# A change to a kernel

A Trainium2 kernel in raw Bass. Each change is traced through the code before it is run; then its result is given, and at the end why.

## The inputs

The reference program's inputs, by name, type and shape:

~~~text
L0_attn_x: float16 [4, 512, 512]
L0_attn_Wq: float16 [512, 512]
L0_attn_Wk: float16 [512, 128]
L0_attn_Wv: float16 [512, 128]
L0_attn_Wo: float16 [512, 512]
L0_ffn_SU_ug: float32 [512]
L0_ffn_SU_dp: float32 [2048]
L0_ffn_Wscale_ug: float32 [4096]
L0_ffn_Wscale_dp: float32 [512]
L0_ffn_W_up: float32 [2048, 512]
L0_ffn_W_gate: float32 [2048, 512]
L0_ffn_W_down: float32 [512, 2048]
L1_attn_Wq: float32 [384, 512]
L1_attn_Wk: float32 [384, 512]
L1_attn_Wv: float32 [384, 512]
L1_attn_Wo: float32 [512, 384]
L1_attn_Wb: float32 [6, 512]
L1_attn_Wa: float32 [6, 512]
L1_attn_Wg: float32 [384, 512]
L1_attn_conv_q: float32 [384, 4]
L1_attn_conv_k: float32 [384, 4]
L1_attn_conv_v: float32 [384, 4]
L1_attn_o_norm_w: float32 [64]
L1_attn_A_log: float32 [6]
L1_attn_dt_bias: float32 [6]
L1_ffn_up_weight: float32 [2048, 512]
L1_ffn_down_weight: float32 [512, 2048]
L1_ffn_up_scale: float32 [2048]
L1_ffn_down_scale: float32 [512]
L1_ffn_output_scale: float32 [1]
~~~

## The kernel

This version passes the check below. Parts that the changes do not touch are left out, as marked.

~~~python
import concourse.bass as bass
from concourse import mybir
from contextlib import ExitStack
F32 = mybir.dt.float32
F16 = mybir.dt.float16
I32 = mybir.dt.int32
ALU = mybir.AluOpType
ACT = mybir.ActivationFunctionType
AX = mybir.AxisListType
P = 128
B, T, D = 4, 512, 512
KT = D // P
TT = T // P
NT = B * TT
NH, NKV = 32, 8
G = NH // NKV
DH = D // NH
VW = 2 * DH
SC = G * TT
INTER = 2048
FT = INTER // P
UG = 2 * FT
# ... lines 23 to 28 stand in the diff
        def sb(name, shape, dt):
            return ctx.enter_context(nc.sbuf_tensor(name, shape, dt))
# ... lines 31 to 43 stand in the diff
        ug_lo = sb("ug_lo", [P, KT, 2 * INTER], F16)
        dn = sb("dn", [P, FT, D], F32)
        su_raw = sb("su_raw", [P, KT], F32)
        sud = sb("sud", [P, FT], F32)
        sudn = sb("sudn", [P, FT], F32)
        wsc = sb("wsc", [P, UG], F32)
        wsd = sb("wsd", [P, D], F32)
# ... lines 51 to 53 left out
        invp = sb("invp", [P, 1 + NCH], F32)
        sun = sb("sun", [P, KT], F32)
        suc = sb("suc", [P, 2, KT], F32)
# ... lines 57 to 63 stand in the diff
        rs = sb("rs", [P, NT], F32)
        h = sb("h", [P, FT, T], F32)
        hflat = h[:, :, :].rearrange("p a b -> p (a b)")
# ... lines 67 to 115 stand in the diff
            sp.dma_start(ident[:, :], d["ident16"]).then_inc(S["const_in"], 16)
            sp.dma_start(had[:, :], d["had"]).then_inc(S["const_in"], 16)
            sp.dma_start(onecol[:, :], d["onecol"]).then_inc(S["const_in"], 16)
            sp.dma_start(su_raw[:, :], d["su_ug"]).then_inc(S["scal_in"], 16)
            sp.dma_start(sud[:, :], d["su_dp"]).then_inc(S["scal_in"], 16)
            sp.dma_start(wsc[:, :], d["wscale_ug"]).then_inc(S["scal_in"], 16)
            sp.dma_start(wsd[:, :], d["wscale_dp"].partition_broadcast(P)).then_inc(S["scal_in"], 16)
            def load_down():
                sp.wait_ge(S["xnT_ps"], NT)
                sp.dma_start(dn[:, :, :], d["down"]).then_inc(S["dn_in"], 16)
            for c in range(NCH):
                if c == 4:
                    load_down()
                if c >= 2:
# ... lines 130 to 170 stand in the diff
                v.bn_stats(st[:, tt, :], x16[:, tt, :]).then_inc(S["stats"], 1)
            for tt in range(NT):
                v.wait_ge(S["stats"], tt + 1)
# ... lines 174 to 177 left out
            for tt in range(NT):
                v.tensor_scalar(xn[:, tt, :], x16[:, tt, :], mv[:, tt, 0:1], rs[:, tt:tt + 1],
                                ALU.subtract, ALU.mult).then_inc(S["xn_ready"], 1)
            v.wait_ge(S["scal_in"], 16 * 4)
# ... lines 182 to 194 left out
            v.tensor_scalar(sudn[:, :], sud[:, :], float(INTER) ** -0.5, None, ALU.mult).then_inc(S["sc_ready"], 1)
# ... lines 196 to 203 left out
            for c in range(NCH):
# ... lines 205 to 230 left out
                v.tensor_scalar(usc[:, 4 * c:4 * c + 4], usc[:, 4 * c:4 * c + 4], powr[:, 0:1],
                                None, ALU.mult).then_inc(S["sc_ready"], 1)
            low_halves(NCH - 1)
            v.wait_ge(S["sc_ready"], 2 * NCH + 1)
            v.tensor_scalar(gsc[:, :], usc[:, FT:UG], 0.5, None, ALU.mult).then_inc(S["sc_ready"], 1)
            v.scalar_tensor_tensor(hsc[:, :], usc[:, 0:FT], 0.5, usc[:, FT:UG], ALU.mult, ALU.mult).then_inc(S["sc_ready"], 1)
            v.wait_ge(S["dn_in"], 16)
            v.wait_ge(S["xnT_ps"], NT)
            v.wait_ge(S["ug_ps"], KT * NCH)
            src, dst = dn, h
            for lv in range(3):
                a = src[:, :, :].rearrange("p (a s c) n -> p a s (c n)", s=2, c=1 << lv)
                o = dst[:, :, :].rearrange("p (a s c) n -> p a s (c n)", s=2, c=1 << lv)
                if lv:
                    v.wait_ge(S["dbf"], 2 * lv)
                v.tensor_tensor(o[:, :, 0, :], a[:, :, 0, :], a[:, :, 1, :], ALU.add).then_inc(S["dbf"], 1)
                v.tensor_tensor(o[:, :, 1, :], a[:, :, 0, :], a[:, :, 1, :], ALU.subtract).then_inc(S["dbf"], 1)
                src, dst = dst, src
            v.wait_ge(S["dbf"], 6)
            for i in range(0, FT // 2, 2):
# ... lines 251 to 361 stand in the diff
                for kt in range(KT):
                    n = b * KT + kt
                    a.wait_ge(S["xnT_ps"], n + 1)
                    a.activation(xnT[:, kt, b * T:(b + 1) * T], bank[4 + n % 4][:, :].bitcast(F16)[:, 0:T],
                                 ACT.Copy).then_inc(S["xnT_ready"], 1)
            for c in range(NCH):
                a.wait_ge(S["suc_ready"], c + 1)
                for kt in range(KT):
                    n = KT * c + kt
                    a.wait_ge(S["ug_ps"], n + 1)
                    a.activation(ug_hi[:, kt, c * 512:(c + 1) * 512], bank[n % 4][:, :], ACT.Copy,
                                 scale=suc[:, c % 2, kt:kt + 1]).then_inc(S["ug_hi_ready"], 1)
            a.wait_ge(S["sc_ready"], 1)
            for n in range(FT):
                q, r = divmod(n, 4)
                ft = 2 * q + r % 2 + (FT // 2) * (r // 2)
# ... lines 378 to 429 stand in the diff
                for kt in range(KT):
                    n = b * KT + kt
                    if n >= 4:
                        pe.wait_ge(S["xnT_ready"], n - 3)
                    bk = bank[4 + n % 4][:, :].bitcast(F16)
                    for tt in range(TT):
                        mm = pe.transpose(bk[:, tt * P:(tt + 1) * P], xn[:, b * TT + tt, kt * P:(kt + 1) * P], ident[:, :])
                    mm.then_inc(S["xnT_ps"], 1)
            for c in range(NCH):
                pe.wait_ge(S["bf2"], 2 * (c + 1))
                for kt in range(KT):
# ... lines 441 to 443 left out
                    pe.matmul(bank[n % 4][:, :], had[:, :], bout[:, kt, :], start=True, stop=True).then_inc(S["ug_ps"], 1)
            pe.wait_ge(S["xnT_ready"], NT)
            for n in range(FT):
                q, r = divmod(n, 4)
                ft = 2 * q + r % 2 + (FT // 2) * (r // 2)
                pe.wait_ge(S["dbf"], 6 + 2 * q + 1 + r // 2)
                if n >= 4:
                    pe.wait_ge(S["dn_ready"], n - 3)
                pe.matmul(bank[4 + n % 4][:, :], had[:, :], dn[:, ft, :], start=True, stop=True).then_inc(S["dn_ps"], 1)
# ... lines 453 to 610 stand in the diff
MT = KW // P
NM = 3 * MT
# ... lines 613 to 625 left out
HT = 2048 // P
# ... lines 627 to 630 left out
    for tt in range(TT):
# ... lines 632 to 635 left out
    for tt in range(TT + 1):
# ... lines 637 to 655 left out
def layer1(nc, d, x1_dram, lt_dram, s_dram, t_dram, out_dram):
# ... lines 657 to 659 left out
    with ctx:
        def sb(name, shape, dt=F32):
            return ctx.enter_context(nc.sbuf_tensor(name, shape, dt))
# ... lines 663 to 669 left out
        ident, upto, after, ones = (cmat[:, i, :] for i in range(4))
# ... lines 671 to 677 left out
        up = sb("up", [P, KT, 2048], F16)
        down = sb("down", [P, HT, D], F16)
# ... lines 680 to 691 left out
        un = sb("un", [P, 1])
# ... lines 693 to 725 left out
        fd, th, sqf, ba = ca, ct, yT[:, 0, :], yT[0:2 * LH, 1, :]
# ... lines 727 to 753 left out
        S = {n: sem("l1_" + n) for n in sum(OWN.values(), []) + [
            "const", "w_in0", "w_in1", "wo_in", "up_in0", "up_in1", "dn_in0", "dn_in1",
            "turns", "m_h", "m_r", "m_a", "m_p", "un_r", "w1h_r", "w1l_r", "up_r", "down_r",
            "pads", "usn_r", "dsc_r", "negA_r", "onw_r"]}
        def settle(eng):
            eng.sem_inc(S["turns"], 1)
        def start(eng, who):
            for n in OWN[who]:
                eng.sem_inc(S[n], ONE + (3 if n in ("v_took", "a_took") else 0))
# ... lines 763 to 1158 left out
                    v.scalar_tensor_tensor(fd[:, :], take("wo", tt)[:, :], 0.5, th[:, :], ALU.mult, ALU.mult).then_inc(S["v_took"], 1)
# ... lines 1160 to 1287 left out
        def _(pe):
# ... lines 1289 to 1300 left out
            with pe.Fori(0, B) as b:
# ... lines 1302 to 1525 left out
                for i in range(NV - VI["wo", TT - 1] - 1):
                    pe.transpose(vfill("spare", i)[0:2, 0:P], hsel[:, :], ident).then_inc(S["v_full"], 1)
def host_layout(i):
    import numpy as np
    c = np.ascontiguousarray
    def rows(a):
        return a.reshape(-1, P, a.shape[-1]).transpose(1, 0, 2)
    def cols(a):
        return c(a.reshape(-1, P).T)
# ... lines 1535 to 1548 stand in the diff
    ug = np.concatenate([a["L0_ffn_W_up"], a["L0_ffn_W_gate"]], 0).T
    o["ug"] = c(rows(ug).reshape(P, KT, NCH, 512).transpose(2, 0, 1, 3))
    o["down"] = c(rows(a["L0_ffn_W_down"].T))
# ... lines 1552 to 1555 left out
    w1 = np.concatenate([a[n] for n in ("L1_attn_Wq", "L1_attn_Wk", "L1_attn_Wv", "L1_attn_Wg", "L1_attn_Wb", "L1_attn_Wa")], 0)
# ... lines 1557 to 1583 left out
def kernel(**inputs):
# ... lines 1585 to 1592 left out
    x1 = nc.dram_tensor("x1_scratch", (B + 1, TT, P, D), F32, kind="Internal").ap()
# ... lines 1594 to 1600 left out
~~~

## The check

Each version is built for the chip and then run in the instruction-level simulator with its race detector on. The run must end, and the outputs must be finite and agree with the reference within bounds. A version can fail by a data race, a semaphore race, a deadlock, NaN or inf, wrong values, a read of memory that it has not written, or a refusal by the build. The simulator fills memory that was never written with NaN and refuses most reads of bytes that still belong to an earlier tile.

## Change 1, to the kernel above

~~~diff
--- before.py
+++ after.py
@@ -23,6 +23,37 @@
 NCH = UG // 4
 ONE = 1
 RAISE = 16.0
+NU = B * NKV
+STEPS = SC // 2
+BSTEPS = NKV * STEPS
+LAG = 9
+SLOTS = 4
+OT = KT + 1
+FFN_STEP = 32
+DOWN_END = (8, 16, 24, 32)
+OUT_STEP = (17, 19, 28, 35)
+Q_STEP, V_STEP, K_STEP = 5, 43, 49
+TEND = B * BSTEPS + OUT_STEP[-1] + 4
+def gb_gate(b, ft):
+    return b * (2 * FT + TT) + 2 * ft
+def gb_down(n):
+    b, tt = divmod(n, TT)
+    return gb_gate(b, FT) + tt
+def misc_order():
+    order = [("k", 0), ("q", 0), ("v", 0)]
+    for t in range(TEND):
+        b, m = t // BSTEPS, t % BSTEPS
+        if t % STEPS == 0 and 0 < t <= NU * STEPS:
+            order.append(("mT", t // STEPS - 1))
+        if t % 16 == Q_STEP and t // 16 + 1 < NU // 2:
+            order.append(("q", t // 16 + 1))
+        if m == V_STEP and b + 1 < B:
+            order.append(("v", b + 1))
+        if m == K_STEP and b + 1 < B:
+            order.append(("k", b + 1))
+        if b and m in OUT_STEP:
+            order.append(("wo", (b - 1) * TT + OUT_STEP.index(m)))
+    return {k: n for n, k in enumerate(order)}
 def layer0(nc, d, x1_dram):
     ctx = ExitStack()
     with ctx:
@@ -31,13 +62,13 @@
         def sem(name):
             return ctx.enter_context(nc.semaphore(name))
         bank = [ctx.enter_context(nc.psum_tensor(f"bank{i}", [P, 512], F32)) for i in range(8)]
-        SA, SB, OB, GB = bank[0:2], bank[2:4], bank[4], bank[5:8]
+        SA, SB, OB, GB, MISC = bank[0:2], bank[2:4], bank[4], bank[5:7], bank[7]
         ident = sb("ident", [P, P], F16)
         onecol = sb("onecol", [P, 1], F32)
         epscol = sb("epscol", [P, 1], F32)
         had = sb("had", [P, P], F32)
-        wq = sb("wq", [P, KT, NKV, P], F16)
-        wk = sb("wk", [P, KT, NKV, P], F16)
+        wq = sb("wq", [P, KT, NH * DH], F16)
+        wk = sb("wk", [P, KT, NKV * DH], F16)
         wv = sb("wv", [P, KT, NKV * DH], F16)
         wo = sb("wo", [P, KT, D], F16)
         ug_hi = sb("ug_hi", [P, KT, 2 * INTER], F16)
@@ -57,7 +88,7 @@
         usc = sb("usc", [P, UG], F32)
         gsc = sb("gsc", [P, FT], F32)
         hsc = sb("hsc", [P, FT], F32)
-        xnT = sb("xnT", [P, KT, (B + 1) * T], F16)
+        xnT = sb("xnT", [P, KT, B * T], F16)
         st = sb("st", [P, NT, 6], F32)
         mv = sb("mv", [P, NT, 2], F32)
         sd = sb("sd", [P, NT], F32)
@@ -67,49 +98,37 @@
         wbuf = [hflat[:, i * 2048:(i + 1) * 2048].rearrange("p (k n) -> p k n", k=KT) for i in range(2)]
         bfly = hflat[:, 4096:6144].rearrange("p (k n) -> p k n", k=KT)
         bout = hflat[:, 6144:8192].rearrange("p (k n) -> p k n", k=KT)
-        q16 = sb("q16", [P, T], F16)
-        kA = sb("kA", [P, T], F16)
-        qB = sb("qB", [P, T], F16)
-        kB = sb("kB", [P, T], F16)
-        mS = sb("mS", [P, TT, P], F16)
+        qs = sb("qs", [P, SLOTS, T], F16)
+        ks = sb("ks", [P, SLOTS, T], F16)
+        qst = sb("qst", [P, 2, T], F16)
+        kst = sb("kst", [P, T], F16)
+        qB = sb("qB", [P, 2, T], F16)
+        mS = sb("mS", [P, 2, TT, P], F16)
         probs = sb("probs", [P, 2 * G, T], F16)
-        vaug = sb("vaug", [P, TT, NKV, VW], F16)
+        vaug = sb("vaug", [P, 2, TT, NKV, VW], F16)
         rl = sb("rl", [P, SC], F32)
-        oT = sb("oT", [P, KT, T], F16)
+        oblk = sb("oblk", [P, SC, 32], F32)
+        otok = sb("otok", [P, SC, 32], F16)
+        oT = sb("oT", [P, OT, T], F16)
         tg = sb("tg", [P, T], F32)
-        gs = sb("gs", [P, T], F32)
         fd = sb("fd", [P, 2, D], F32)
         th = sb("th", [P, 2, D], F32)
         xres = sb("xres", [P, 2, D], F16)
         x1 = th
-        oblk = fd[:, 0, :].rearrange("p (c d) -> p c d", d=32)
-        otok = fd[:, 1, 0:T // 2].bitcast(F16).rearrange("p (c d) -> p c d", d=32)
         dflat = dn[:, :, :].rearrange("p a b -> p (a b)").bitcast(F16).rearrange("p (i t n) -> p i t n", i=2, t=NT)
         x16, xn = dflat[:, 0], dflat[:, 1]
         S = {n: sem(n) for n in (
-            "turns", "x_in0", "x_in1", "x_in2", "x_in3", "const_in", "w_in0", "w_in1", "dn_in", "proj_in", "scal_in",
+            "x_in0", "x_in1", "x_in2", "x_in3", "const_in", "w_in0", "w_in1", "dn_in", "proj_in", "scal_in",
             "stats", "mvr", "sd_ready", "rs_ready", "xn_ready", "xnT_ps", "xnT_ready",
             "amax_ready", "amax_all", "pow_a", "pow_b", "suc_ready", "bf1", "bf2", "ug_ps", "ug_hi_ready", "ug_lo_ready",
-            "sc_ready", "dbf", "dn_ps", "dn_ready", "init",
-            "q_ps", "k_ps", "q_ready", "k_ready", "sa_ps", "max_done", "mT_ps", "qka_ready",
-            "sb_ps", "p_ready", "pv_done", "o_free", "rl_ready", "o_done", "v_ps", "v_ready",
-            "gate_ps", "tanh_ready", "gs_done", "up_ps", "h_ready",
-            "oT_ready", "down_ps", "fd_done", "th_ready", "g2_done", "wo_ps", "y_done", "x1_ready", "x1_out0", "x1_out1", "xres_in0", "xres_in1", "spare_in")}
-        def settle(eng):
-            eng.sem_inc(S["turns"], 1)
-        OWN0 = {
-            "pe": ["sa_ps", "sb_ps", "mT_ps"],
-            "act": [],
-            "dve": ["qka_ready", "h_ready", "gs_done", "fd_done", "x1_ready", "y_done", "o_free", "o_done", "oT_ready"],
-            "sp": ["x1_out0", "x1_out1"],
-        }
-        def start(eng, who):
-            for n in OWN0[who]:
-                eng.sem_inc(S[n], ONE)
+            "sc_ready", "dbf", "dn_ps", "dn_ready", "init", "slots_set", "heads_in0", "heads_in1", "heads_in2", "heads_in3",
+            "sa_ps", "max_done", "sb_ps", "p_ready", "pv_done", "o_free", "rl_ready", "o_done", "oT_ready",
+            "mb_full", "mb_took", "gb_full", "gb_took", "tanh_ready", "th_ready", "g2_done",
+            "x1_ready", "x1_out0", "x1_out1", "xres_in0", "xres_in1", "spare_in")}
+        MB = misc_order()
         block = ctx.enter_context(nc.Block())
         @block.sync
         def _(sp):
-            start(sp, "sp")
             for b in range(B):
                 sp.dma_start(x16[:, b * TT:(b + 1) * TT, :],
                              d["x"][b].rearrange("(t p) n -> p t n", p=P)).then_inc(S[f"x_in{b}"], 16)
@@ -130,41 +149,55 @@
                     sp.wait_ge(S["bf1"], (c - 1) * 2)
                     sp.wait_ge(S["amax_ready"], c)
                 sp.dma_start(wbuf[c % 2], d["ug"][c]).then_inc(S[f"w_in{c % 2}"], 16)
-            sp.dma_start(wq[:, :, :, :], d["wq"]).then_inc(S["proj_in"], 16)
-            sp.dma_start(wk[:, :, :, :], d["wk"]).then_inc(S["proj_in"], 16)
+            sp.dma_start(wq[:, :, :], d["wq"]).then_inc(S["proj_in"], 16)
+            sp.dma_start(wk[:, :, :], d["wk"]).then_inc(S["proj_in"], 16)
             sp.dma_start(wv[:, :, :], d["wv"]).then_inc(S["proj_in"], 16)
             sp.dma_start(wo[:, :, :], d["wo"]).then_inc(S["proj_in"], 16)
             sp.dma_start(x1_dram[B].rearrange("t p n -> (t p) n"), d["ug"][0].rearrange("p k n -> (p k) n")).then_inc(S["spare_in"], 16)
-            with sp.Fori(0, B) as b:
-                for tt in range(TT):
-                    sp.wait_ge(S["x1_ready"], (b * TT + tt - 1 if tt >= 2 else b * TT) + ONE)
-                    settle(sp)
+            def load_heads(u):
+                b, g, slot = u // NKV, u % NKV, u % SLOTS
+                sp.wait_ge(S["mb_took"], MB["q", u // 2] + 1)
+                sp.wait_ge(S["mb_took"], MB["k", b] + 1)
+                if u < SLOTS:
+                    sp.wait_ge(S["slots_set"], 2)
+                else:
+                    sp.wait_ge(S["sb_ps"], (u - SLOTS + 1) * SC)
+                for j in range(G):
+                    r = 64 * (u % 2) + DH * j
+                    sp.dma_start(qs[32 * j:32 * j + DH, slot, :], qst[r:r + DH, u // 2 % 2, :]).then_inc(S[f"heads_in{slot}"], 16)
+                    sp.dma_start(ks[32 * j:32 * j + DH, slot, :], kst[DH * g:DH * g + DH, :]).then_inc(S[f"heads_in{slot}"], 16)
+            load_heads(0)
+            load_heads(1)
+            for t in range(TEND):
+                b, m = t // BSTEPS - 1, t % BSTEPS
+                if t % STEPS == STEPS - 2 and 1 < t // STEPS + 2 < NU:
+                    load_heads(t // STEPS + 2)
+                if b >= 0 and m in OUT_STEP:
+                    tt = OUT_STEP.index(m)
+                    n = b * TT + tt
+                    if n >= 2:
+                        sp.wait_ge(S["x1_ready"], n - 1)
                     sp.dma_start(xres[:, tt % 2, :], d["x"][b, tt * P:(tt + 1) * P, :]).then_inc(S[f"xres_in{tt % 2}"], 16)
-                    if tt == 0:
-                        continue
-                    sp.wait_ge(S["x1_ready"], b * TT + tt + ONE)
-                    settle(sp)
-                    sp.dma_start(x1_dram[b, tt - 1], x1[:, (tt - 1) % 2, :]).then_inc(S[f"x1_out{(tt - 1) % 2}"], 16)
-                sp.wait_ge(S["x1_ready"], b * TT + TT + ONE)
-                settle(sp)
-                sp.dma_start(x1_dram[b, TT - 1], x1[:, 1, :]).then_inc(S["x1_out1"], 16)
-            sp.wait_ge(S["x1_out0"], 16 * NT // 2 + ONE)
-            sp.wait_ge(S["x1_out1"], 16 * NT // 2 + ONE)
+                if b >= 0 and m - 3 in OUT_STEP:
+                    tt = OUT_STEP.index(m - 3)
+                    n = b * TT + tt
+                    sp.wait_ge(S["x1_ready"], n + 1)
+                    sp.dma_start(x1_dram[b, tt], x1[:, tt % 2, :]).then_inc(S[f"x1_out{tt % 2}"], 16)
+            sp.wait_ge(S["x1_out0"], 16 * NT // 2)
+            sp.wait_ge(S["x1_out1"], 16 * NT // 2)
             sp.wait_ge(S["spare_in"], 16)
         @block.gpsimd
         def _(pool):
-            pool.memset(mS[:, :, :], 0.0).then_inc(S["init"], 1)
-            pool.memset(vaug[:, :, :, :], 1.0).then_inc(S["init"], 1)
+            pool.memset(mS[:, :, :, :], 0.0).then_inc(S["init"], 1)
+            pool.memset(vaug[:, :, :, :, :], 1.0).then_inc(S["init"], 1)
             pool.memset(epscol[:, :], 1e-5).then_inc(S["init"], 1)
-            for kt in range(KT):
-                pool.memset(xnT[:, kt, B * T:], 0.0).then_inc(S["init"], 1)
+            pool.memset(qs[:, :, :], 0.0).then_inc(S["slots_set"], 1)
             for c in range(1 + NCH):
                 pool.wait_ge(S["amax_ready"], c + 1)
                 pool.partition_all_reduce(amaxa[:, c:c + 1], amax[:, c:c + 1], P,
                                           bass.bass_isa.ReduceOp.max).then_inc(S["amax_all"], 1)
         @block.vector
         def _(v):
-            start(v, "dve")
             for tt in range(NT):
                 if tt % TT == 0:
                     v.wait_ge(S[f"x_in{tt // TT}"], 16)
@@ -251,111 +284,100 @@
                 lo, hi = slice(i, i + 2), slice(i + FT // 2, i + FT // 2 + 2)
                 v.tensor_tensor(dn[:, lo, :], h[:, lo, :], h[:, hi, :], ALU.add).then_inc(S["dbf"], 1)
                 v.tensor_tensor(dn[:, hi, :], h[:, lo, :], h[:, hi, :], ALU.subtract).then_inc(S["dbf"], 1)
-            v.sem_inc(S["max_done"], 2)
-            def row_max(un, i):
-                v.wait_ge(S["sa_ps"], un * SC + i + 1 + ONE)
+            def row_max(n):
+                v.wait_ge(S["sa_ps"], n + 1)
+                u, i = divmod(n, SC)
                 qt, j = divmod(i, G)
-                v.tensor_reduce(mS[:, qt, 32 * j + DH:32 * j + DH + 1], SA[i % 2][:, :], AX.X,
+                v.tensor_reduce(mS[:, u % 2, qt, 32 * j + DH:32 * j + DH + 1], SA[n % 2][:, :], AX.X,
                                 ALU.max).then_inc(S["max_done"], 1)
-            def k_copy(un):
-                v.wait_ge(S["k_ready"], un + 1)
-                v.wait_ge(S["sb_ps"], un * SC + ONE)
-                v.tensor_copy(kB[:, :], kA[:, :]).then_inc(S["qka_ready"], 1)
-            def q_aug(un):
-                v.wait_ge(S["mT_ps"], un + 1 + ONE)
-                v.tensor_tensor(qB[:, :], q16[:, :], GB[0][:, :].bitcast(F16)[:, 0:T],
-                                ALU.subtract).then_inc(S["qka_ready"], 1)
-            def gate_mul(u, t):
-                v.wait_ge(S["tanh_ready"], u * 2 + t + 1)
-                v.wait_ge(S["h_ready"], u * 2 + t + ONE)
-                v.scalar_tensor_tensor(gs[:, :], tg[:, :], 1.0, GB[2 - t][:, :],
-                                       ALU.add, ALU.mult).then_inc(S["gs_done"], 1)
-            def up_mul(u, g, t):
-                v.wait_ge(S["gs_done"], u * 2 + t + 1 + ONE)
-                v.wait_ge(S["up_ps"], u * 2 + t + 1)
-                ft = g * 2 + t
-                v.scalar_tensor_tensor(h[:, ft, :], GB[2 * t][:, :], hsc[:, ft:ft + 1],
-                                       gs[:, :], ALU.mult, ALU.mult).then_inc(S["h_ready"], 1)
-            def normalise(b, g):
-                u, pair = b * NKV + g, b * KT + g // 2
-                v.wait_ge(S["pv_done"], u * TT + TT + 2)
-                v.wait_ge(S["o_done"], u + ONE)
-                v.transpose(oblk.rearrange("p c d -> p (c d)"), OB[:, :]).then_inc(S["o_free"], 1)
-                v.wait_ge(S["o_free"], u + 1 + ONE)
+            def q_aug(u):
+                v.wait_ge(S["mb_full"], MB["mT", u] + 1)
+                v.wait_ge(S[f"heads_in{u % SLOTS}"], 128 * (u // SLOTS + 1))
+                if u >= 2:
+                    v.wait_ge(S["sb_ps"], (u - 1) * SC)
+                v.tensor_tensor(qB[:, u % 2, :], qs[:, u % SLOTS, :], MISC[:, :].bitcast(F16)[:, 0:T],
+                                ALU.subtract).then_inc(S["mb_took"], 1)
+            def gate_mul(b, ft):
+                v.wait_ge(S["tanh_ready"], b * FT + ft + 1)
+                n = gb_gate(b, ft)
+                v.scalar_tensor_tensor(tg[:, :], tg[:, :], 1.0, GB[n % 2][:, :], ALU.add, ALU.mult).then_inc(S["gb_took"], 1)
+            def up_mul(b, ft):
+                n = gb_gate(b, ft) + 1
+                v.wait_ge(S["gb_took"], n)
+                v.wait_ge(S["gb_full"], n + 1)
+                v.scalar_tensor_tensor(h[:, ft, :], GB[n % 2][:, :], hsc[:, ft:ft + 1], tg[:, :],
+                                       ALU.mult, ALU.mult).then_inc(S["gb_took"], 1)
+            def to_tokens(u):
+                v.wait_ge(S["pv_done"], (u + 1) * TT)
+                if u:
+                    v.wait_ge(S["o_done"], u)
+                v.transpose(oblk[:, :, :].rearrange("p c d -> p (c d)"), OB[:, :]).then_inc(S["o_free"], 1)
+            def divide(u):
+                g = u % NKV
+                v.wait_ge(S["o_free"], u + 1)
                 v.reciprocal(rl[:, :].rearrange("p (c d) -> p c d", d=1), oblk[:, :, DH:DH + 1]).then_inc(S["rl_ready"], 1)
                 v.wait_ge(S["rl_ready"], u + 1)
-                if g % 2 == 0:
-                    v.wait_ge(S["oT_ready"], pair + ONE)
+                if g % 2 == 0 and u:
+                    v.wait_ge(S["oT_ready"], u // 2)
                 v.tensor_tensor(otok[:, :, DH * (g % 2):DH * (g % 2) + DH], oblk[:, :, 0:DH],
                                 rl[:, :].rearrange("p (c d) -> p c d", d=1).to_broadcast([P, SC, DH]),
                                 ALU.mult).then_inc(S["o_done"], 1)
-                if g % 2:
-                    v.wait_ge(S["o_done"], u + 1 + ONE)
-                    v.transpose(oT[:, g // 2, :], otok.rearrange("p c d -> p (c d)")).then_inc(S["oT_ready"], 1)
-            v.wait_ge(S["init"], 3 + KT)
+            def to_features(u):
+                pair = u // 2
+                v.wait_ge(S["o_done"], u + 1)
+                if pair >= OT:
+                    v.wait_ge(S["mb_full"], MB["wo", ((pair - OT) // KT) * TT + TT - 1] + 1)
+                v.transpose(oT[:, pair % OT, :], otok[:, :, :].rearrange("p c d -> p (c d)")).then_inc(S["oT_ready"], 1)
+            def scale_down(n):
+                k = gb_down(n)
+                v.wait_ge(S["gb_full"], k + 1)
+                if n >= 2:
+                    v.wait_ge(S["x1_ready"], n - 1)
+                v.tensor_tensor(fd[:, n % 2, :], GB[k % 2][:, :], wsd[:, :], ALU.mult).then_inc(S["gb_took"], 1)
+            def second_gate(n):
+                v.wait_ge(S["th_ready"], n + 1)
+                v.scalar_tensor_tensor(th[:, n % 2, :], th[:, n % 2, :], 1.0, fd[:, n % 2, :],
+                                       ALU.add, ALU.mult).then_inc(S["g2_done"], 1)
+            def gated(n):
+                v.wait_ge(S["g2_done"], n + 1)
+                v.wait_ge(S["mb_full"], MB["wo", n] + 1)
+                v.scalar_tensor_tensor(fd[:, n % 2, :], MISC[:, :], 0.5, th[:, n % 2, :],
+                                       ALU.mult, ALU.mult).then_inc(S["mb_took"], 1)
+            def residual(n):
+                v.wait_ge(S["mb_took"], MB["wo", n] + 1)
+                v.wait_ge(S[f"xres_in{n % 2}"], 16 * (n // 2 + 1))
+                v.tensor_tensor(x1[:, n % 2, :], fd[:, n % 2, :], xres[:, n % 2, :], ALU.add).then_inc(S["x1_ready"], 1)
+            v.wait_ge(S["init"], 3)
             v.wait_ge(S["dn_ready"], FT)
             v.wait_ge(S["sc_ready"], 2 * NCH + 3)
-            for i in range(SC):
-                row_max(0, i)
-            k_copy(0)
-            q_aug(0)
-            with v.Fori(0, B) as b:
-                for g in range(NKV - 1):
-                    u = b * NKV + g
-                    for i in range(SC):
-                        if i == 0:
-                            v.wait_ge(S["mT_ps"], u + 1 + ONE)
-                        row_max(u + 1, i)
-                        if i == 2:
-                            gate_mul(u, 0)
-                        if i == 9:
-                            up_mul(u, g, 0)
-                    k_copy(u + 1)
-                    q_aug(u + 1)
-                    gate_mul(u, 1)
-                    normalise(b, g)
-                    up_mul(u, g, 1)
-                u = b * NKV + (NKV - 1)
-                gate_mul(u, 0)
-                up_mul(u, NKV - 1, 0)
-                normalise(b, NKV - 1)
-                gate_mul(u, 1)
-                up_mul(u, NKV - 1, 1)
-                def ffn_out(tt):
-                    n = b * TT + tt
-                    v.wait_ge(S["down_ps"], n + 1)
-                    v.wait_ge(S["x1_ready"], (n - 1 if tt >= 2 else b * TT) + ONE)
-                    v.tensor_tensor(fd[:, tt % 2, :], GB[1 + tt % 2][:, :], wsd[:, :], ALU.mult).then_inc(S["fd_done"], 1)
-                    v.wait_ge(S["th_ready"], n + 1)
-                    v.scalar_tensor_tensor(th[:, tt % 2, :], th[:, tt % 2, :], 1.0, fd[:, tt % 2, :],
-                                           ALU.add, ALU.mult).then_inc(S["g2_done"], 1)
-                def result(tt):
-                    n = b * TT + tt
-                    v.wait_ge(S["g2_done"], n + 1)
-                    v.wait_ge(S["wo_ps"], n + 1)
-                    v.scalar_tensor_tensor(fd[:, tt % 2, :], SB[tt % 2][:, :], 0.5, th[:, tt % 2, :],
-                                           ALU.mult, ALU.mult).then_inc(S["y_done"], 1)
-                    v.wait_ge(S["y_done"], n + 1 + ONE)
-                    v.wait_ge(S[f"x1_out{tt % 2}"], (b * 2 + tt // 2) * 16 + ONE)
-                    v.wait_ge(S[f"xres_in{tt % 2}"], (b * 2 + tt // 2 + 1) * 16)
-                    v.tensor_tensor(x1[:, tt % 2, :], fd[:, tt % 2, :], xres[:, tt % 2, :], ALU.add).then_inc(S["x1_ready"], 1)
-                un = (b + 1) * NKV
-                for tt in range(TT):
-                    for i in range(4 * tt, 4 * tt + 4):
-                        if i == 0:
-                            v.wait_ge(S["mT_ps"], un + ONE)
-                        row_max(un, i)
-                    if tt == TT - 1:
-                        k_copy(un)
-                        q_aug(un)
-                    ffn_out(tt)
-                    if tt:
-                        result(tt - 1)
-                result(TT - 1)
+            for t in range(TEND):
+                b, m = t // BSTEPS, t % BSTEPS
+                if t < NU * STEPS:
+                    row_max(2 * t)
+                    row_max(2 * t + 1)
+                if t % STEPS == 0 and 0 < t <= NU * STEPS:
+                    q_aug(t // STEPS - 1)
+                if b < B and m > FFN_STEP and m % 2:
+                    gate_mul(b, (m - FFN_STEP) // 2)
+                if t > FFN_STEP + 1 and (t - 2) // BSTEPS < B and (t - 2) % BSTEPS >= FFN_STEP and t % 2 == 0:
+                    up_mul((t - 2) // BSTEPS, ((t - 2) % BSTEPS - FFN_STEP) // 2)
+                if t % STEPS == 2 and 0 <= t // STEPS - 2 < NU:
+                    to_tokens(t // STEPS - 2)
+                if t % STEPS == 3 and 0 <= t // STEPS - 2 < NU:
+                    divide(t // STEPS - 2)
+                if t % STEPS == 4 and 0 <= t // STEPS - 2 < NU and t // STEPS % 2:
+                    to_features(t // STEPS - 2)
+                if b and m in DOWN_END:
+                    scale_down((b - 1) * TT + DOWN_END.index(m))
+                if b and m - 2 in DOWN_END:
+                    second_gate((b - 1) * TT + DOWN_END.index(m - 2))
+                if b and m - 1 in OUT_STEP:
+                    gated((b - 1) * TT + OUT_STEP.index(m - 1))
+                if b and m - 2 in OUT_STEP:
+                    residual((b - 1) * TT + OUT_STEP.index(m - 2))
         @block.scalar
         def _(a):
-            start(a, "act")
-            a.wait_ge(S["init"], 3 + KT)
+            a.wait_ge(S["init"], 3)
             a.wait_ge(S["mvr"], NT)
             a.activation(sd[:, :], mv[:, :, 1], ACT.Sqrt, bias=epscol[:, :]).then_inc(S["sd_ready"], 1)
             for b in range(B):
@@ -378,52 +400,66 @@
                 a.wait_ge(S["dn_ps"], n + 1)
                 a.activation(dn[:, ft, :], bank[4 + n % 4][:, :], ACT.Copy,
                              scale=sudn[:, ft:ft + 1]).then_inc(S["dn_ready"], 1)
-            a.sem_inc(S["p_ready"], 2)
             a.wait_ge(S["const_in"], 48)
             a.wait_ge(S["sc_ready"], 2 * NCH + 3)
-            def projections(un, first):
-                a.wait_ge(S["q_ps"], un + 1)
-                a.wait_ge(S["sa_ps"], un * SC + ONE)
-                a.wait_ge(S["qka_ready"], un * 2 + ONE)
-                a.activation(q16[:, :], GB[0][:, :], ACT.Copy).then_inc(S["q_ready"], 1)
-                a.wait_ge(S["k_ps"], un + 1)
-                a.activation(kA[:, :], (SA[0] if first else GB[1])[:, :], ACT.Identity, bias=onecol[:, :]).then_inc(S["k_ready"], 1)
-            def batch_start(b):
-                a.wait_ge(S["v_ps"], b + 1)
-                a.activation(vaug[:, :, :, 0:DH],
-                             OB[:, :].rearrange("p (t g c) -> p t g c", t=TT, g=NKV), ACT.Copy).then_inc(S["v_ready"], 1)
-                projections(b * NKV, True)
-            def exps(u, i):
-                a.wait_ge(S["sb_ps"], u * SC + i + 1 + ONE)
-                a.wait_ge(S["pv_done"], u * TT + i // G + 1)
-                a.activation(probs[:, i % (2 * G), :], SB[i % 2][:, :], ACT.Exp,
+            a.activation(ks[:, :, :], qs[:, :, :], ACT.Identity, bias=onecol[:, :]).then_inc(S["slots_set"], 1)
+            def evict_k(b):
+                a.wait_ge(S["mb_full"], MB["k", b] + 1)
+                if b:
+                    for slot in range(SLOTS):
+                        a.wait_ge(S[f"heads_in{slot}"], 128 * (b * NKV // SLOTS))
+                a.activation(kst[:, :], MISC[:, :], ACT.Copy).then_inc(S["mb_took"], 1)
+            def evict_q(i):
+                a.wait_ge(S["mb_full"], MB["q", i] + 1)
+                if i >= 2:
+                    for u in (2 * i - 4, 2 * i - 3):
+                        a.wait_ge(S[f"heads_in{u % SLOTS}"], 128 * (u // SLOTS + 1))
+                a.activation(qst[:, i % 2, :], MISC[:, :], ACT.Copy).then_inc(S["mb_took"], 1)
+            def evict_v(b):
+                a.wait_ge(S["mb_full"], MB["v", b] + 1)
+                if b >= 2:
+                    a.wait_ge(S["pv_done"], (b - 1) * NKV * TT)
+                a.activation(vaug[:, b % 2, :, :, 0:DH], MISC[:, :].rearrange("p (t g c) -> p t g c", t=TT, g=NKV),
+                             ACT.Copy).then_inc(S["mb_took"], 1)
+            def exps(n):
+                a.wait_ge(S["sb_ps"], n + 1)
+                if n >= 2 * G:
+                    a.wait_ge(S["pv_done"], n // G - 1)
+                a.activation(probs[:, n % (2 * G), :], SB[n % 2][:, :], ACT.Exp,
                              scale=float(DH) ** -0.5).then_inc(S["p_ready"], 1)
-            def tanh_gate(u, g, t):
-                a.wait_ge(S["gate_ps"], u * 2 + t + 1)
-                a.wait_ge(S["gs_done"], u * 2 + t + ONE)
-                ft = g * 2 + t
-                a.activation(tg[:, :], GB[2 - t][:, :], ACT.Tanh,
-                             scale=gsc[:, ft:ft + 1]).then_inc(S["tanh_ready"], 1)
-            batch_start(0)
-            with a.Fori(0, B) as b:
-                for g in range(NKV):
-                    u = b * NKV + g
-                    if g < NKV - 1:
-                        projections(u + 1, False)
-                    for i in range(SC):
-                        exps(u, i)
-                        if i == 1:
-                            tanh_gate(u, g, 0)
-                    tanh_gate(u, g, 1)
-                batch_start(b + 1)
-                for tt in range(TT):
-                    n = b * TT + tt
-                    a.wait_ge(S["fd_done"], n + 1 + ONE)
-                    a.wait_ge(S[f"x1_out{tt % 2}"], (b * 2 + tt // 2) * 16 + ONE)
-                    a.activation(th[:, tt % 2, :], fd[:, tt % 2, :], ACT.Tanh, scale=0.5).then_inc(S["th_ready"], 1)
+            def tanh_gate(b, ft):
+                n = gb_gate(b, ft)
+                a.wait_ge(S["gb_full"], n + 1)
+                if ft:
+                    a.wait_ge(S["gb_took"], n)
+                elif b:
+                    a.wait_ge(S["gb_took"], gb_gate(b - 1, FT))
+                a.activation(tg[:, :], GB[n % 2][:, :], ACT.Tanh, scale=gsc[:, ft:ft + 1]).then_inc(S["tanh_ready"], 1)
+            def tanh_down(n):
+                a.wait_ge(S["gb_took"], gb_down(n) + 1)
+                if n >= 2:
+                    a.wait_ge(S[f"x1_out{n % 2}"], 16 * (n // 2))
+                a.activation(th[:, n % 2, :], fd[:, n % 2, :], ACT.Tanh, scale=0.5).then_inc(S["th_ready"], 1)
+            evict_k(0)
+            evict_q(0)
+            evict_v(0)
+            for t in range(TEND):
+                b, m = t // BSTEPS, t % BSTEPS
+                if b < B and m > FFN_STEP and m % 2:
+                    tanh_gate(b, (m - FFN_STEP) // 2)
+                if 0 <= t - LAG < NU * STEPS:
+                    exps(2 * (t - LAG))
+                    exps(2 * (t - LAG) + 1)
+                if t % 16 == Q_STEP + 1 and t // 16 + 1 < NU // 2:
+                    evict_q(t // 16 + 1)
+                if m == V_STEP + 1 and b + 1 < B:
+                    evict_v(b + 1)
+                if m == K_STEP + 1 and b + 1 < B:
+                    evict_k(b + 1)
+                if b and m - 1 in DOWN_END:
+                    tanh_down((b - 1) * TT + DOWN_END.index(m - 1))
         @block.tensor
         def _(pe):
-            start(pe, "pe")
             pe.wait_ge(S["const_in"], 48)
             for b in range(B):
                 pe.wait_ge(S["xn_ready"], (b + 1) * TT)
@@ -453,158 +489,125 @@
             pe.wait_ge(S["proj_in"], 64)
             pe.wait_ge(S["dn_ready"], FT)
             pe.wait_ge(S["ug_lo_ready"], KT * NCH)
-            pe.sem_inc(S["pv_done"], 2)
             def xnb(b, kt):
-                return xnT[:, kt, bass.ds(b * T, T)]
-            def project_q(un, b, g):
-                pe.wait_ge(S["qka_ready"], un * 2 + ONE)
-                if g == 0:
-                    pe.wait_ge(S["h_ready"], un * 2 + ONE)
+                return xnT[:, kt, b * T:(b + 1) * T]
+            def project_q(i):
+                pe.wait_ge(S["mb_took"], MB["q", i])
+                b, tile = divmod(i, KT)
                 for kt in range(KT):
-                    mm = pe.matmul(GB[0][:, :], wq[:, kt, g, :], xnb(b, kt), start=kt == 0, stop=kt == KT - 1)
-                mm.then_inc(S["q_ps"], 1)
-            def project_k(un, b, g):
-                if g == 0:
-                    pe.wait_ge(S["max_done"], un * SC + 2)
-                else:
-                    pe.wait_ge(S["fd_done"], b * TT + ONE)
-                    pe.wait_ge(S["gs_done"], (un - 1) * 2 + ONE)
-                    pe.wait_ge(S["k_ready"], un)
+                    mm = pe.matmul(MISC[:, :], wq[:, kt, tile * P:(tile + 1) * P], xnb(b, kt), start=kt == 0, stop=kt == KT - 1)
+                mm.then_inc(S["mb_full"], 1)
+            def project_k(b):
+                if b:
+                    pe.wait_ge(S["mb_took"], MB["k", b])
                 for kt in range(KT):
-                    mm = pe.matmul((GB[1] if g else SA[0])[:, :], wk[:, kt, g, :], xnb(b, kt), start=kt == 0, stop=kt == KT - 1)
-                mm.then_inc(S["k_ps"], 1)
-            def score_a(un, i):
+                    mm = pe.matmul(MISC[:, :], wk[:, kt, :], xnb(b, kt), start=kt == 0, stop=kt == KT - 1)
+                mm.then_inc(S["mb_full"], 1)
+            def project_v(b):
+                pe.wait_ge(S["mb_took"], MB["v", b])
+                for tt in range(TT):
+                    for kt in range(KT):
+                        mm = pe.matmul(MISC[:, tt * P:(tt + 1) * P], xnT[:, kt, b * T + tt * P:b * T + (tt + 1) * P],
+                                       wv[:, kt, :], start=kt == 0, stop=kt == KT - 1)
+                mm.then_inc(S["mb_full"], 1)
+            def project_o(n):
+                b, tt = divmod(n, TT)
+                pe.wait_ge(S["mb_took"], MB["wo", n])
+                pe.wait_ge(S["oT_ready"], (b + 1) * KT)
+                for kt in range(KT):
+                    mm = pe.matmul(MISC[:, :], oT[:, (b * KT + kt) % OT, tt * P:(tt + 1) * P], wo[:, kt, :],
+                                   start=kt == 0, stop=kt == KT - 1)
+                mm.then_inc(S["mb_full"], 1)
+            def turn_maxima(u):
+                pe.wait_ge(S["mb_took"], MB["mT", u])
+                pe.wait_ge(S["max_done"], (u + 1) * SC)
+                bk = MISC[:, :].bitcast(F16)
+                for qt in range(TT):
+                    mm = pe.transpose(bk[:, qt * P:(qt + 1) * P], mS[:, u % 2, qt, :], ident[:, :])
+                mm.then_inc(S["mb_full"], 1)
+            def score_a(n):
+                u, i = divmod(n, SC)
                 qt, j = divmod(i, G)
-                pe.wait_ge(S["max_done"], un * SC + i + 1)
-                pe.matmul(SA[i % 2][:, :], q16[32 * j:32 * j + 32, qt * P:(qt + 1) * P],
-                          kA[32 * j:32 * j + 32, :], start=True, stop=True).then_inc(S["sa_ps"], 1)
-            def maxima(un, first):
-                pe.wait_ge(S["max_done"], un * SC + SC + 2)
+                pe.matmul(SA[n % 2][:, :], qs[32 * j:32 * j + 32, u % SLOTS, qt * P:(qt + 1) * P],
+                          ks[32 * j:32 * j + 32, u % SLOTS, :], start=True, stop=True).then_inc(S["sa_ps"], 1)
+            def score_b(n):
+                u, i = divmod(n, SC)
+                kt, j = divmod(i, G)
+                pe.matmul(SB[n % 2][:, :], ks[32 * j:32 * j + 32, u % SLOTS, kt * P:(kt + 1) * P],
+                          qB[32 * j:32 * j + 32, u % 2, :], start=True, stop=True).then_inc(S["sb_ps"], 1)
+            def four_scores(t):
+                first, second = t < NU * STEPS, t >= LAG
+                if first and t % STEPS == 0:
+                    u = t // STEPS
+                    pe.wait_ge(S[f"heads_in{u % SLOTS}"], 128 * (u // SLOTS + 1))
+                if second and (t - LAG) % STEPS == 0:
+                    pe.wait_ge(S["mb_took"], MB["mT", (t - LAG) // STEPS] + 1)
+                if first and t:
+                    pe.wait_ge(S["max_done"], 2 * t)
+                if second and t > LAG:
+                    pe.wait_ge(S["p_ready"], 2 * (t - LAG))
                 if first:
-                    pe.wait_ge(S["q_ready"], un + 1)
-                else:
-                    pe.wait_ge(S["h_ready"], un * 2 - 1 + ONE)
-                bk = GB[0][:, :].bitcast(F16)
-                for qt in range(TT):
-                    mm = pe.transpose(bk[:, qt * P:(qt + 1) * P], mS[:, qt, :], ident[:, :])
-                mm.then_inc(S["mT_ps"], 1)
-            def score_b(u, i):
-                kt, j = divmod(i, G)
-                pe.wait_ge(S["p_ready"], u * SC + i + 1)
-                pe.matmul(SB[i % 2][:, :], kB[32 * j:32 * j + 32, kt * P:(kt + 1) * P],
-                          qB[32 * j:32 * j + 32, :], start=True, stop=True).then_inc(S["sb_ps"], 1)
-            def weigh(u, g, kt):
-                pe.wait_ge(S["p_ready"], u * SC + G * kt + G + 2)
-                if kt == 0:
-                    pe.wait_ge(S["o_free"], u + ONE)
+                    score_a(2 * t)
+                    score_a(2 * t + 1)
+                if second:
+                    score_b(2 * (t - LAG))
+                    score_b(2 * (t - LAG) + 1)
+            def weigh(w):
+                u, kt = divmod(w, TT)
+                b, g = divmod(u, NKV)
+                pe.wait_ge(S["p_ready"], G * w + G)
+                if kt == 0 and u:
+                    pe.wait_ge(S["o_free"], u)
+                if kt == 0 and g == 0:
+                    pe.wait_ge(S["mb_took"], MB["v", b] + 1)
                 for j in range(G):
-                    mm = pe.matmul(OB[32 * j:32 * j + 32, :], vaug[:, kt, g, :], probs[:, (G * kt + j) % (2 * G), :],
+                    mm = pe.matmul(OB[32 * j:32 * j + 32, :], vaug[:, b % 2, kt, g, :], probs[:, (G * w + j) % (2 * G), :],
                                    start=kt == 0, stop=kt == TT - 1)
                 mm.then_inc(S["pv_done"], 1)
-            def ffn_mm(u, b, g, n, last):
-                grp, r = divmod(n, 8)
-                t, up = divmod(grp, 2)
-                bk = GB[2 * t] if up else GB[2 - t]
-                if r == 0:
-                    if grp == 0:
-                        pe.wait_ge(S["h_ready"], u * 2 + ONE)
-                        pe.wait_ge(S["fd_done"], b * TT + ONE)
-                    if grp == 1:
-                        pe.wait_ge(S["qka_ready"], u * 2 + 2 + ONE)
-                        if not last:
-                            pe.wait_ge(S["q_ready"], u + 2)
-                    if grp == 2:
-                        pe.wait_ge(S["gs_done"], u * 2 + ONE)
-                        if not last:
-                            pe.wait_ge(S["k_ready"], u + 2)
-                    if grp == 3:
-                        pe.wait_ge(S["gs_done"], u * 2 + 1 + ONE)
+            def ffn_mm(b, c, r):
+                n = gb_gate(b, 0) + c
+                ft, up = divmod(c, 2)
+                if r == 0 and n >= 2:
+                    pe.wait_ge(S["gb_took"], n - 1)
                 kt, part = divmod(r, 2)
                 w = (ug_hi, ug_lo)[part]
-                col = (g * 2 + t) * P + (0 if up else INTER)
-                mm = pe.matmul(bk[:, :], w[:, kt, col:col + P], xnb(b, kt), start=r == 0, stop=r == 7)
-                if r == 7:
-                    mm.then_inc(S["up_ps" if up else "gate_ps"], 1)
-            def batch_start(b):
-                pe.wait_ge(S["o_free"], b * NKV + ONE)
-                for tt in range(TT):
-                    for kt in range(KT):
-                        mm = pe.matmul(OB[:, tt * P:(tt + 1) * P], xnT[:, kt, bass.ds(b * T + tt * P, P)],
-                                       wv[:, kt, :], start=kt == 0, stop=kt == KT - 1)
-                mm.then_inc(S["v_ps"], 1)
-                project_q(b * NKV, b, 0)
-                project_k(b * NKV, b, 0)
-            def await_first(un):
-                pe.wait_ge(S["q_ready"], un + 1)
-                pe.wait_ge(S["k_ready"], un + 1)
-            batch_start(0)
-            await_first(0)
-            for i in range(SC):
-                score_a(0, i)
-            maxima(0, True)
-            with pe.Fori(0, B) as b:
-                pe.wait_ge(S["v_ready"], b + 1)
-                settle(pe)
-                for g in range(NKV):
-                    u, last = b * NKV + g, g == NKV - 1
-                    if not last:
-                        project_q(u + 1, b, g + 1)
-                        project_k(u + 1, b, g + 1)
-                    for n in range(8):
-                        ffn_mm(u, b, g, n, last)
-                    pe.wait_ge(S["qka_ready"], u * 2 + 2 + ONE)
-                    for i in range(SC):
-                        if not last:
-                            if i == 0:
-                                pe.wait_ge(S["q_ready"], u + 2)
-                                pe.wait_ge(S["k_ready"], u + 2)
-                                pe.wait_ge(S["y_done"], b * TT + ONE)
-                            score_a(u + 1, i)
-                        score_b(u, i)
-                        if i > G and i % G == 1:
-                            weigh(u, g, i // G - 1)
-                        ffn_mm(u, b, g, 8 + i, last)
-                    weigh(u, g, TT - 1)
-                    if not last:
-                        maxima(u + 1, False)
-                    for n in range(24, 32):
-                        ffn_mm(u, b, g, n, last)
-                un = (b + 1) * NKV
-                def down(tt):
-                    bk = GB[1 + tt % 2]
-                    if tt == 0:
-                        pe.wait_ge(S["gs_done"], u * 2 + 2 + ONE)
-                        pe.wait_ge(S["h_ready"], u * 2 + 2 + ONE)
-                    if tt >= 2:
-                        pe.wait_ge(S["fd_done"], b * TT + tt - 1 + ONE)
-                    for ft in range(FT):
-                        if ft % 4 == 3:
-                            if tt == 0 and ft == 3:
-                                await_first(un)
-                            score_a(un, 4 * tt + ft // 4)
-                        mm = pe.matmul(bk[:, :], h[:, ft, tt * P:(tt + 1) * P], dn[:, ft, :],
-                                       start=ft == 0, stop=ft == FT - 1)
-                    mm.then_inc(S["down_ps"], 1)
-                def project(tt):
-                    if tt == 0:
-                        pe.wait_ge(S["oT_ready"], b * KT + KT + ONE)
-                        pe.wait_ge(S["p_ready"], u * SC + SC + 2)
-                    if tt >= 2:
-                        pe.wait_ge(S["y_done"], b * TT + tt - 1 + ONE)
-                    for kt in range(KT):
-                        mm = pe.matmul(SB[tt % 2][:, :], oT[:, kt, tt * P:(tt + 1) * P], wo[:, kt, :],
-                                       start=kt == 0, stop=kt == KT - 1)
-                    mm.then_inc(S["wo_ps"], 1)
-                batch_start(b + 1)
-                down(0)
-                down(1)
-                project(0)
-                down(2)
-                project(1)
-                down(3)
-                maxima(un, True)
-                project(2)
-                project(3)
+                col = ft * P + (0 if up else INTER)
+                mm = pe.matmul(GB[n % 2][:, :], w[:, kt, col:col + P], xnb(b, kt), start=r == 0, stop=r == 2 * KT - 1)
+                if r == 2 * KT - 1:
+                    mm.then_inc(S["gb_full"], 1)
+            def down_mm(n, ft):
+                k = gb_down(n)
+                if ft == 0:
+                    pe.wait_ge(S["gb_took"], k - 1)
+                    pe.wait_ge(S["gb_took"], gb_gate(n // TT, FT))
+                mm = pe.matmul(GB[k % 2][:, :], h[:, ft, n % TT * P:(n % TT + 1) * P], dn[:, ft, :], start=ft == 0, stop=ft == FT - 1)
+                if ft == FT - 1:
+                    mm.then_inc(S["gb_full"], 1)
+            project_k(0)
+            project_q(0)
+            project_v(0)
+            for t in range(TEND):
+                b, m = t // BSTEPS, t % BSTEPS
+                if t < NU * STEPS + LAG:
+                    four_scores(t)
+                if t % 2 and t > LAG and (t - LAG - 2) // 2 < NU * TT:
+                    weigh((t - LAG - 2) // 2)
+                for half in range(2):
+                    if b and m < FFN_STEP:
+                        down_mm((b - 1) * TT + m // 8, 2 * (m % 8) + half)
+                    if b < B and m >= FFN_STEP:
+                        for r in range(KT * half, KT * half + KT):
+                            ffn_mm(b, m - FFN_STEP, r)
+                    if half == 0 and t % STEPS == 0 and 0 < t <= NU * STEPS:
+                        turn_maxima(t // STEPS - 1)
+                if t % 16 == Q_STEP and t // 16 + 1 < NU // 2:
+                    project_q(t // 16 + 1)
+                if m == V_STEP and b + 1 < B:
+                    project_v(b + 1)
+                if m == K_STEP and b + 1 < B:
+                    project_k(b + 1)
+                if b and m in OUT_STEP:
+                    project_o((b - 1) * TT + OUT_STEP.index(m))
 HD = 64
 LH = 6
 KW = LH * HD
@@ -1535,14 +1538,8 @@
     a = {n: np.asarray(v) for n, v in i.items()}
     o = {}
     o["x"] = c(a["L0_attn_x"])
-    wq = a["L0_attn_Wq"].reshape(D, NKV, G, DH)
-    wk = a["L0_attn_Wk"].reshape(D, NKV, 1, DH)
-    q = np.zeros((D, NKV, G, 32), wq.dtype)
-    q[..., 0:DH] = wq
-    k = np.zeros((D, NKV, G, 32), wk.dtype)
-    k[..., 0:DH] = wk
-    o["wq"] = c(rows(q.reshape(D, NKV * P)).reshape(P, KT, NKV, P))
-    o["wk"] = c(rows(k.reshape(D, NKV * P)).reshape(P, KT, NKV, P))
+    o["wq"] = c(rows(a["L0_attn_Wq"]))
+    o["wk"] = c(rows(a["L0_attn_Wk"]))
     o["wv"] = c(rows(a["L0_attn_Wv"]))
     wo = a["L0_attn_Wo"].reshape(KT, 2, G, DH, D).transpose(0, 2, 1, 3, 4)
     o["wo"] = c(rows(wo.reshape(D, D)))
~~~

### Trace

1. Hunks, in order.
 - Constants: STEPS = 8, BSTEPS = 64, NU = 32, LAG = 9, TEND = 4·64 + 35 + 4 = 295; new `gb_gate`, `gb_down`, `misc_order`.
 - PSUM: GB shrinks to banks 5 and 6; MISC is bank 7. `wq` and `wk` lose their padding.
 - Buffers: `xnT` loses its zero tail. New `qs`, `ks` (4 slots), `qst`, `kst`, doubled `qB`, `mS`, `vaug`, own `oblk`, `otok`, 5-slot `oT`. `kB`, `gs`, `q16`, `kA` go.
 - Semaphores: `turns`, ONE offsets, `start` and `settle` go from layer 0; `mb_full/mb_took`, `gb_full/gb_took`, `heads_in0..3`, `slots_set` come.
 - SP: `load_heads`, xres loads and x1 stores in an unrolled loop.
 - Pool: memset of `qs`, no `xnT` memsets.
 - DVE, ACT, PE: Fori loops become one unrolled loop over t.
 - Host: `wq`, `wk` unpadded.

2. Space, per partition. The new set `qs` 4, `ks` 4, `qst` 2, `kst` 1, `qB` 2, `mS` 2, `vaug` 4, `oblk` 2, `otok` 1, `oT` 5 is 27 KiB. The replaced set (`q16`, `kA`, `qB`, `kB`, `mS`, `vaug`, `oT`, `gs`) is 4 + 1 + 2 + 4 + 2 = 13 KiB. `wq` drops 8 to 4, `wk` 8 to 1, `xnT` 20 to 16, so 15 KiB is freed against 14 KiB of growth. Space closes.

3. MISC ring. `misc_order` starts k0, q0, v0; PE issues `project_k(0)`, `project_q(0)` (took ≥ 1), `project_v(0)` (took ≥ 2). In the loop mT falls on multiples of 8, q on t % 16 = 5, v on m = 43, k on m = 49, wo on m = 17, 19, 28, 35; no two share a t. Can ACT's and DVE's increments of `mb_took` mix? Fill n waits for took ≥ n and take n waits for full ≥ n+1, so the increments form one chain. Closed. Bank 7's earlier reader is the dn eviction, covered by `pe.wait_ge(S["dn_ready"], FT)`.

4. Head slots. `load_heads(u)` issues 8 DMAs, 128 on `heads_in{u % 4}`. Row `64 * (u % 2) + DH * j` picks head j of the group in a 128-feature tile, matching unpadded `wq`; `kst` rows 16g fit 8 groups of 16. Is a slot overwritten while read? Unit u waits for sb_ps ≥ (u−3)·16, the last score_b of u−4. At t = 54 (u = 8) it needs q4 (filled at 53, evicted at 54) and k1 (filled at 49, evicted at 50). `evict_q(i)` waits for units 2i−4 and 2i−3, `evict_k(b)` for all earlier units. Closed.

5. Slot initialisation. `pool.memset(qs[:, :, :], 0.0).then_inc(S["slots_set"], 1)` writes; `a.activation(ks[:, :, :], qs[:, :, :], ACT.Identity, bias=onecol[:, :])` reads. ACT waits for init ≥ 3, which precedes the `qs` memset, and not for slots_set ≥ 1. Is the read ordered? It follows `a.wait_ge(S["sc_ready"], 2 * NCH + 3)`. Pool's `partition_all_reduce` follows the memset, and its `amax_all` presumably feeds the DVE scales, but that wait is in lines left out. The Trainium skill's GPSIMD page says a core begins the next instruction after its own share of the previous one, and completion joins all eight cores, so a completed reduce implies a finished memset. This stays a possible race, not an established one.

6. GB ring. A batch uses 36 entries: 32 gate/up, then 4 down. `gb_gate(0, 16)` = 32, `gb_down(0)` = 32. PE fills entry c at t = 32 + c, so entries 0..31 take t = 32..63.
 DVE takes: `gate_mul(0, ft)` at odd t from 33 to 63 (ft 0..15). `up_mul` uses `(t - 2) % BSTEPS - FFN_STEP) // 2` at even t: t = 34 gives ft 0, t = 62 gives ft 14, t = 64 gives ft 15. After DVE's t = 63, gb_took is 16 + 15 = 31; the 32nd comes only from DVE's t = 64.

7. PE at t = 64 (b = 1, m = 0). `four_scores(64)` issues score_a(128), (129) and score_b(110), (111). No `weigh`, as t is even. Then half 0: `down_mm(0, 0)` runs `pe.wait_ge(S["gb_took"], k - 1)` (31, met) and `pe.wait_ge(S["gb_took"], gb_gate(n // TT, FT))`, which is ≥ 32. Only after that, in the same half, stands `if half == 0 and t % STEPS == 0 and 0 < t <= NU * STEPS: turn_maxima(t // STEPS - 1)`, here turn_maxima(7).

8. Does DVE reach the 32nd take without turn_maxima(7)? DVE at t = 64, in program order: row_max(128), row_max(129), supplied by the scores just issued; then `q_aug(t // STEPS - 1)` = q_aug(7), beginning `v.wait_ge(S["mb_full"], MB["mT", u] + 1)`; gate_mul is skipped since m = 0; then `up_mul(0, 15)`. So q_aug(7) stands ahead of up_mul(0, 15) and needs the mb_full increment of turn_maxima(7).
 Could another fill meet it? mb_full is counted in `misc_order`; entry ("mT", 7) is filled only by turn_maxima(7), and PE fills later entries after it. Could another take supply 32? `scale_down(0)` is at m = 8, further along the same DVE queue.
 Thus PE waits for up_mul(0, 15), which queues behind q_aug(7), which waits for a transpose behind PE's wait. The PSUM page of the Trainium skill calls the VectorE queue strict FIFO, and the TensorE page allows only LDWEIGHTS to move ahead, with MATMULs in program order. The cycle holds on every schedule.

9. Is t = 64 reached? Earlier multiples of 8 have b = 0, so no down_mm precedes turn_maxima; at t = 32, 40, 48 and 56 half 0 calls ffn_mm. At t = 40, c = 8, n = 8, the wait is gb_took ≥ 7: gates 0..3 and ups 0..2 are taken by DVE's t = 39, before q_aug(4). At t = 56, n = 24 needs 23, met at t = 55. These pass, and the cycle first closes at t = 64.

10. The other places, briefly. `mS` half u % 2 is rewritten after q_aug(u−2) saw its transpose complete. `to_tokens(u)` waits for o_done u before rewriting `oblk`, and `otok` reuse waits for oT_ready. `to_features` for pair 5 waits for batch 0's last wo (t = 99, against t = 108). `fd` reuse waits for x1_ready, `th` for x1_out, `xres` for x1_ready n−1. `tanh_gate` waits for the prior up_mul through gb_took. The last store is at t = 294 < 295. All close.

11. Ranking. The `qs` read in step 5 comes earlier but is probably ordered through the Pool queue. The certain fault is at t = 64: PE blocks in `down_mm(0, 0)` on gb_took ≥ 32 while DVE blocks in `q_aug(7)` on the transposed maxima that PE has yet to issue. The forecast is a deadlock.

Verdict before the run: it deadlocks (chance of passing: 4 in 100).

### Result

The version deadlocked.

~~~text
DeadlockException: Deadlock detected!
simulate(): machine quiescent with 9 timeline(s) still parked — deadlock:
  Core 0: PE waits for DVE, DVE waits for PE.
  The program has branches, so an instruction said to be still to come may never run.
  Core 0: PE is stuck at I-5925 (Matmult, kernel.py:583): gb_took (Sem149) is 31 and must be >= 32. DVE I-1302 (TensorScalarPtr, kernel.py:308) would add 1, but comes 3 instructions after I-1298, where DVE is stuck; 112 more instructions would add to it.
  Core 0: DVE is stuck at I-1298 (EventSemaphore, just before kernel.py:298): mb_full (Sem146) is 16 and must be >= 17. PE I-5931 (Matmult, kernel.py:526) would add 1, but comes 5 instructions after I-5925, where PE is stuck; 55 more instructions would add to it.
  Core 0: PL is stuck at I-9188 (EventSemaphore, just after kernel.py:197): barrier_Pool_Activation_PE_DVE_SP_gather (Sem96) is 0 and must be >= 4. SP I-9185 (Drain, just after kernel.py:185) would add 1, but comes 232 instructions after I-202, where SP is stuck; 7 more instructions would add to it.
  Core 0: SP is stuck at I-202 (EventSemaphore, just before kernel.py:167): mb_took (Sem147) is 16 and must be >= 18. ACT I-3396 (Activation, kernel.py:417) would add 1, but comes 25 instructions after I-3358, where ACT is stuck; 55 more instructions would add to it.
  Core 0: ACT is stuck at I-3358 (EventSemaphore, just before kernel.py:428): sb_ps (Sem139) is 112 and must be >= 113. PE I-5938 (Matmult, kernel.py:536) would add 1, but comes 10 instructions after I-5925, where PE is stuck; 399 more instructions would add to it.
~~~

## Trying a fix

Steps 6 to 8 found it: PE's `gb_took` 31 of 32 is `down_mm(0, 0)`, DVE's `mb_full` 16 of 17 is `q_aug(7)`. A repair must issue `turn_maxima` before `down_mm`. Step 5's `qs` read also gets its own wait on `slots_set`, its ordering being only likely.

~~~diff
--- before.py
+++ after.py
@@ -403,4 +403,5 @@
             a.wait_ge(S["const_in"], 48)
             a.wait_ge(S["sc_ready"], 2 * NCH + 3)
+            a.wait_ge(S["slots_set"], 1)
             a.activation(ks[:, :, :], qs[:, :, :], ACT.Identity, bias=onecol[:, :]).then_inc(S["slots_set"], 1)
             def evict_k(b):
@@ -593,4 +594,6 @@
                 if t % 2 and t > LAG and (t - LAG - 2) // 2 < NU * TT:
                     weigh((t - LAG - 2) // 2)
+                if t % STEPS == 0 and 0 < t <= NU * STEPS:
+                    turn_maxima(t // STEPS - 1)
                 for half in range(2):
                     if b and m < FFN_STEP:
@@ -599,6 +602,4 @@
                         for r in range(KT * half, KT * half + KT):
                             ffn_mm(b, m - FFN_STEP, r)
-                    if half == 0 and t % STEPS == 0 and 0 < t <= NU * STEPS:
-                        turn_maxima(t // STEPS - 1)
                 if t % 16 == Q_STEP and t // 16 + 1 < NU // 2:
                     project_q(t // 16 + 1)
~~~

At t = 64 the transpose needs max_done 128, already awaited by `four_scores(64)`, and mb_took 16, already reached. `q_aug(7)` then runs, `up_mul(0, 15)` raises gb_took to 32, and `down_mm(0, 0)` proceeds. The same order serves t = 128, 192 and 256. MISC order and all counts stay unchanged; the added ACT wait needs only the Pool memset. The later down, wo and store steps close on recount, so the remaining risk is a race or value fault hidden by the deadlock. Chance of passing: 85 in 100.

The patched version passed the check.

The run confirms that `turn_maxima` ahead of both halves removes the deadlock in the simulator (not run on a chip). The patch cures it, giving up half 0's matmuls between scores and transposes at each multiple of 8 from t = 32 to t = 256; at t = 8, 16 and 24 half 0 has none. "A repair must issue `turn_maxima` before `down_mm`" is false: by the printed code `up_mul` ahead of `q_aug` on DVE would also serve, since PE fills the entry that each `up_mul` takes one trip earlier. The wait on `slots_set` was not tested alone; its need rested on left-out lines.

## Why change 1 failed

A blocked wait holds whatever follows it on its queue: by the Trainium skill's PSUM page the VectorE queue is strict FIFO, and its TensorE page keeps MATMULs in program order, so a chip would hang too (not run). Before the change DVE ran `up_mul(u, NKV - 1, 1)` ahead of `q_aug(un)`, so `down(0)` could wait for `h` although `maxima(un, True)` stood after `down(3)`.

The trace in hindsight. Steps 6 to 8 decided it, and they hold; the message confirms their counts. In it sb_ps at 112 also fits score_b(110) and (111) having been issued. Step 9's counts, 7 at t = 40 and 23 at t = 56, recount correctly. Step 5's possible race on `qs` rested on left-out lines. The first run went past that read with no race reported before it ended in the deadlock; the patched version adds a wait on `slots_set` before that read, so its run alone does not settle whether the read was ordered without it.

To carry over. When work on several in-order engines is reordered, check in every trip, period boundaries included, that the engines meet their mutual hand-offs in compatible order: here the last delayed `up_mul` of a batch stood behind a `q_aug` whose producer stood behind the wait for that `up_mul`.
